# A change to a kernel

A Trainium2 kernel in raw Bass. Each change is traced through the code before it is run; then its result is given, and at the end why.

## The inputs

From the reference program:

~~~python
kernel_name = 'mk_conv_seq_d2_conv_nchw512_r2_c64233'
~~~

The reference program's inputs, by name, type and shape:

~~~text
x: float32 [8, 256, 48, 48]
L0_conv_Wk: float32 [256, 256]
L0_conv_bk: float32 [256]
L0_conv_Wq: float32 [256, 256]
L0_conv_bq: float32 [256]
L0_conv_Wv: float32 [256, 256]
L0_conv_bv: float32 [256]
L0_conv_Wp: float32 [256, 256]
L0_conv_bp: float32 [256]
L1_conv_w_qkv: float32 [768, 256]
L1_conv_w_dw: float32 [768, 1, 5, 5]
L1_conv_w_pw: float32 [96, 8, 8]
L1_conv_w_proj: float32 [256, 512]
L1_conv_bn_gamma: float32 [256]
L1_conv_bn_beta: float32 [256]
~~~

## The kernel

This version passes the check below. Parts that the changes do not touch are left out, as marked.

~~~python
from contextlib import ExitStack
import concourse.bass as bass
from concourse import mybir
from concourse.alu_op_type import AluOpType as ALU
ACT = mybir.ActivationFunctionType
F32 = mybir.dt.float32
F32R = mybir.dt.float32r
AX = mybir.AxisListType
P = 128
NIMG, C, H, W = 8, 256, 48, 48
HW = H * W
CT = C // P
CHUNK = 8 * W
NCH = HW // CHUNK
HEADS0, HD0 = 8, 32
PAIR = 2 * P
NPAIR = HW // PAIR
DIM, SCALE5 = 8, 5
NU = 6
PARTS = (1, 2, 1, 2, 0, 0)
HALVES = (0, 0, 1, 1, 0, 1)
EPS_ATT, EPS_BN = 1e-15, 1e-5
NG = 8
PY, PX = H // 2, W // 4
PLANE = PY * PX
ROW = PX + 1
PADDED = (PY + 1) * ROW
COLUMNS = (2, 3, 0, 1)
NB = 16
HB = NB // 2
KROWS = 3
OUTS = DIM * NG
WINDOW = PY * ROW
DT, AG = -(-NG * PADDED // P), HW // (2 * P)
DG = -(-DT // 2)
QPAD = DT * P
PRODUCTS = ((0, 0, 0), (0, 1, 0), (2, 0, 1), (2, 1, 1))
SEG = (0, None, DG, 2 * DG)
NTR = 2 * DG
SPIN = HW // 2
SPINS = [[lane // 16 * 16 + 2 * k + lane % 2 for lane in range(32)] for k in range(DIM)]
def slot_of(product):
    _, source, half = PRODUCTS[product]
    return 2 * source + half
def wait_count(eng, sem, value):
    if isinstance(value, int) and value <= 0:
        return
    eng.wait_ge(sem, value)
def settle(eng, value):
    return value if isinstance(value, int) else eng.snap(value)
def image_of(array, i):
    return array[i] if isinstance(i, int) else array[bass.ds(i, 1)].rearrange("o p c t -> p (o c) t")
def cut(array, *shapes):
    pieces, first = [], 0
    for shape in shapes:
        size = 1
        for n in shape:
            size *= n
        names = "abc"[:len(shape)]
        pieces.append(array[:, first:first + size].rearrange(
            f"p ({' '.join(names)}) -> p {' '.join(names)}", **{k: n for k, n in zip(names, shape)}))
        first += size
    return pieces
def phase_l0(nc, dram, sem):
    with ExitStack() as ctx:
        def sb(name, shape, dtype=F32):
            return ctx.enter_context(nc.sbuf_tensor(name, shape, dtype))
        def ps(name, shape):
            return ctx.enter_context(nc.psum_tensor(name, shape, F32))
        xs = sb("xs", [P, 2, CT, HW])
        xhi = sb("xhi", [P, 2, CT, HW], F32R)
        xlo = sb("xlo", [P, 2, CT, HW], F32R)
        wkqv = sb("wkqv", [P, CT, 3 * C])
        whi = sb("whi", [P, CT, 3 * C], F32R)
        wlo = sb("wlo", [P, CT, 3 * C], F32R)
        wp = sb("wp", [P, CT, C])
        bqv = sb("bqv", [P, 2, C])
        bkp = sb("bkp", [P, 2, CT])
        ident = sb("ident0", [P, P])
        mask32 = sb("mask32", [P, P])
        keys = sb("keys", [P, CT, HW])
        nmax = sb("nmax", [P, CT])
        ksum = sb("ksum", [P, CT])
        rk = sb("rk", [P, CT])
        vT = sb("vT", [P, HW // P, C])
        ekT = sb("ekT", [P, 2, 2, C])
        ctxm = sb("ctxm", [P, CT, P])
        qs = sb("qs", [P, NPAIR, 2, HEADS0, HD0])
        qmx = sb("qmx", [P, 2, 2 * HEADS0])
        qsm = sb("qsm", [P, 2, 2 * HEADS0])
        qrc = sb("qrc", [P, 2, 2 * HEADS0])
        mthi = sb("mthi", [P, CT, C], F32R)
        mtlo = sb("mtlo", [P, CT, C], F32R)
        qnhi = sb("qnhi", [P, 2, CT, PAIR], F32R)
        qnlo = sb("qnlo", [P, 2, CT, PAIR], F32R)
        kx = ps("kx", [P, 2, 512])
        qv = ps("qv", [P, 4, 512])
# ... lines 98 to 103 stand in the diff
            sem(f"l0_{n}") for n in (
                "w_in wkqv_in w_hi w_lo x_in0 x_in1 x_out0 x_out1 hi_ready lo_ready k_filled k_freed nmax_ready exp_done "
                "qv_filled v_done q_added e_filled e_freed ctx_step ctx_masked rk_ready m_filled mthi_ready mtlo_ready qnlo_ready q_maxed "
                "q_shifted q_exp q_summed q_recip q_ready x_filled x1_done").split())
        x_in, x_out = (x_in0, x_in1), (x_out0, x_out1)
        NW = 5
        NE = 2 * NPAIR
        NK = CT * NCH
        PIECES = 4
        PIECE = HW // PIECES
        x_first = [sem(f"l0_x_first{s}") for s in range(PIECES)]
        def piece(array, par, s):
            return array[:, par, :, s * PIECE:(s + 1) * PIECE]
        def split_input(eng, par, it):
            eng.wait_ge(x_in[1 - par], (it + 1) * 16)
            return 1 - par
        block = ctx.enter_context(nc.Block())
        @block.sync
        def _(sp):
            sp.dma_start(wkqv[:], dram["wkqv"]).then_inc(wkqv_in, 16)
            for s in range(PIECES):
                sp.dma_start(piece(xs, 0, s), dram["x"][0][:, :, s * PIECE:(s + 1) * PIECE]).then_inc(x_first[s], 16)
            for dst, name in ((wp, "wp"), (bqv, "bqv"), (bkp, "bkp"), (ident, "ident"), (mask32, "mask32")):
                sp.dma_start(dst[:], dram[name]).then_inc(w_in, 16)
            sp.dma_start(xs[:, 1], dram["x"][1]).then_inc(x_in[1], 16)
            for it in range(0, NIMG // 2 - 1):
                for par in range(2):
                    written = settle(sp, (2 * it + par + 1) * NPAIR)
                    stored = settle(sp, (it + 1) * 16)
                    here = settle(sp, 2 * it + par)
                    there = settle(sp, 2 * it + par + 2)
                    sp.wait_ge(x1_done, written)
                    sp.dma_start(image_of(dram["x1"], here),
                                 xs[:, par]).then_inc(x_out[par], 16)
                    sp.wait_ge(x_out[par], stored)
                    sp.dma_start(xs[:, par], image_of(dram["x"], there)).then_inc(x_in[par], 16)
            for par in range(2):
                n = NIMG - 2 + par
                sp.wait_ge(x1_done, (n + 1) * NPAIR)
                sp.dma_start(dram["x1"][n], xs[:, par]).then_inc(x_out[par], 16)
            for par in range(2):
# ... lines 145 to 151 stand in the diff
                (lhi, llo), (rhi, rlo) = left, right
                nc.tensor.matmul(out, lhi, rhi, start=start, stop=False, skip_group_check=True)
                nc.tensor.matmul(out, lhi, rlo, start=False, stop=False, skip_group_check=True)
                return nc.tensor.matmul(out, llo, rhi, start=False, stop=stop, skip_group_check=True)
            def image(n, par):
                def x_part(kc, first, size):
                    return tuple(x[:, par, kc, first:first + size] for x in (xhi, xlo))
                def w_part(kc, first, size):
# ... lines 160 to 165 stand in the diff
                        pe.wait_ge(k_freed, n * NK + g - 1)
                    for kc in range(CT):
                        mm = product3(kx[:, (g + 1) % 2, :CHUNK], w_part(kc, m * P, P), x_part(kc, c * CHUNK, CHUNK),
                                      kc == 0, kc == CT - 1)
                    mm.then_inc(k_filled, 1)
# ... lines 171 to 176 stand in the diff
                                          w_part(kc, C, 2 * C), kc == 0, kc == CT - 1)
                    mm.then_inc(qv_filled, 1)
                def turn_keys(g):
                    if g == 0:
                        pe.wait_ge(exp_done, (n + 1) * CT)
                    wait_count(pe, e_freed, n * NE + g - 1)
                    if g < 2:
                        wait_count(pe, qnlo_ready, n * NPAIR)
                    for t in range(2):
                        for h in range(CT):
                            mm = nc.tensor.transpose(ebank(g)[:, t, h * P:(h + 1) * P],
                                                     keys[:, h, (2 * g + t) * P:(2 * g + t + 1) * P], ident[:])
                    mm.then_inc(e_filled, 1)
                def context(g):
                    pe.wait_ge(e_freed, n * NE + g + 1)
                    pe.wait_ge(v_done, n * NPAIR + g + 1)
                    if g == 0:
                        pe.wait_ge(k_freed, (n + 1) * NK)
                    for t in range(2):
                        for h in range(CT):
                            mm = nc.tensor.matmul(kx[:, 0, h * P:(h + 1) * P],
                                                  vT[:, 2 * g + t, h * P:(h + 1) * P],
                                                  ekT[:, g % 2, t, h * P:(h + 1) * P],
                                                  start=(g == 0 and t == 0 and h == 0),
                                                  stop=(g == NPAIR - 1 and t == 1), skip_group_check=True)
                    mm.then_inc(ctx_step, 1)
                def turn_queries(g):
                    k = NPAIR + g
                    pe.wait_ge(q_ready, n * NPAIR + g + 1)
                    pe.wait_ge(e_freed, n * NE + k - 1)
                    if g >= 2:
                        pe.wait_ge(qnlo_ready, n * NPAIR + g - 1)
                    for t in range(2):
                        for h in range(CT):
                            src = qs[:, g, t, 4 * h:4 * h + 4, :].rearrange("p a b -> p (a b)")
                            mm = nc.tensor.transpose(ebank(k)[:, h, t * P:(t + 1) * P], src, ident[:])
                    mm.then_inc(e_filled, 1)
# ... lines 214 to 234 stand in the diff
                        turn_keys(g - 2)
                    if g >= 3:
                        context(g - 3)
                for g in range(NPAIR - 2, NPAIR):
                    turn_keys(g)
                    context(g - 1)
                turn_queries(0)
                context(NPAIR - 1)
# ... lines 243 to 254 stand in the diff
            for it in range(1, NIMG // 2):
                for par in range(2):
                    image(2 * it + par, par)
        @block.scalar
        def _(act):
            act.wait_ge(wkqv_in, 16)
            nc.scalar.copy(whi[:], wkqv[:]).then_inc(w_hi, 1)
            def high(par, s):
                nc.scalar.copy(piece(xhi, par, s), piece(xs, par, s)).then_inc(hi_ready, 1)
            for s in range(PIECES):
                act.wait_ge(x_first[s], 16)
                high(0, s)
            act.wait_ge(w_in, 16 * NW)
            def image(n, par, it, nxt):
                def exponentials(g):
                    act.wait_ge(e_filled, n * NE + g + 1)
                    wait_count(act, ctx_step, n * NPAIR + g - 1)
                    nc.scalar.copy(ekT[:, g % 2], ebank(g)).then_inc(e_freed, 1)
                def exp_q(g):
                    act.wait_ge(q_shifted, n * NPAIR + g + 1)
                    nc.scalar.activation(qs[:, g], qs[:, g], ACT.Exp).then_inc(q_exp, 1)
                wait_count(act, e_filled, n * NE)
                for g in range(NK):
                    m, c = g // NCH, g % NCH
                    act.wait_ge(k_filled, n * NK + g + 1)
                    nc.scalar.activation(keys[:, m, c * CHUNK:(c + 1) * CHUNK], kx[:, (g + 1) % 2, :CHUNK],
                                         ACT.Identity, bias=bkp[:, 0, m:m + 1]).then_inc(k_freed, 1)
                wait_count(act, rk_ready, n)
                for m in range(CT):
                    act.wait_ge(nmax_ready, n * CT + m + 1)
                    nc.scalar.activation(keys[:, m, :], keys[:, m, :], ACT.Exp, bias=nmax[:, m:m + 1],
                                         accum_out=ksum[:, m:m + 1]).then_inc(exp_done, 1)
                for g in range(NPAIR):
# ... lines 288 to 297 stand in the diff
                    act.wait_ge(e_filled, n * NE + NPAIR + g + 1)
                    wait_count(act, x_filled, n * NPAIR + (g - 1 if g >= 2 else 0))
                    nc.scalar.copy(qnhi[:, g % 2], ebank(NPAIR + g)).then_inc(e_freed, 1)
                for g in range(2):
                    queries(g)
                act.wait_ge(m_filled, n + 1)
                act.wait_ge(rk_ready, n + 1)
# ... lines 305 to 311 stand in the diff
            for par in range(2):
                image(par, par, 0, True)
            for it in range(1, NIMG // 2 - 1):
                for par in range(2):
                    image(2 * it + par, par, it, True)
            for par in range(2):
                image(NIMG - 2 + par, par, NIMG // 2 - 1, par == 0)
        @block.gpsimd
        def _(pool):
            def low(n, par, s):
# ... lines 322 to 329 stand in the diff
                    qh = qs[:, g].rearrange("p t h d -> p (t h) d")
                    nc.gpsimd.tensor_tensor(qh, qh, qrc[:, g % 2].rearrange("p (h o) -> p h o", o=1).to_broadcast(
                        [P, 2 * HEADS0, HD0]), ALU.mult).then_inc(q_ready, 1)
                if nxt:
                    for s in range(PIECES):
                        low(n + 1, 1 - par, s)
            for par in range(2):
                image(par, par, True)
            for it in range(1, NIMG // 2 - 1):
                for par in range(2):
                    image(2 * it + par, par, True)
            for par in range(2):
                image(NIMG - 2 + par, par, par == 0)
        @block.vector
# ... lines 344 to 349 stand in the diff
                    dve.wait_ge(qv_filled, n * NPAIR + g + 1)
                    if g == 0:
                        wait_count(dve, ctx_step, n * NPAIR)
                    nc.vector.tensor_tensor(vT[:, 2 * g:2 * g + 2, :], qv[:, 2 * (g % 2):2 * (g % 2) + 2, C:2 * C],
                                            bqv[:, 1:2, :].to_broadcast([P, 2, C]), ALU.add).then_inc(v_done, 1)
                def shift_q(g):
                    if g == 0:
                        wait_count(dve, e_filled, n * NE)
                    q = qs[:, g].rearrange("p t h d -> p t (h d)")
                    qh = qs[:, g].rearrange("p t h d -> p (t h) d")
                    nc.vector.tensor_tensor(q, qv[:, 2 * (g % 2):2 * (g % 2) + 2, 0:C],
                                            bqv[:, 0:1, :].to_broadcast([P, 2, C]), ALU.add).then_inc(q_added, 1)
                    dve.wait_ge(q_added, n * NPAIR + g + 1)
                    nc.vector.tensor_reduce(qmx[:, g % 2], qh, AX.X, ALU.max).then_inc(q_maxed, 1)
                    dve.wait_ge(q_maxed, n * NPAIR + g + 1)
                    nc.vector.tensor_tensor(qh, qh, qmx[:, g % 2].rearrange("p (h o) -> p h o", o=1).to_broadcast(
                        [P, 2 * HEADS0, HD0]), ALU.subtract).then_inc(q_shifted, 1)
                def sum_q(g):
                    qh = qs[:, g].rearrange("p t h d -> p (t h) d")
                    dve.wait_ge(q_exp, n * NPAIR + g + 1)
                    nc.vector.tensor_reduce(qsm[:, g % 2], qh, AX.X, ALU.add).then_inc(q_summed, 1)
                    dve.wait_ge(q_summed, n * NPAIR + g + 1)
                    wait_count(dve, q_ready, n * NPAIR + g - 1)
                    nc.vector.reciprocal(qrc[:, g % 2], qsm[:, g % 2]).then_inc(q_recip, 1)
                def low_q(g):
                    dve.wait_ge(e_freed, n * NE + NPAIR + g + 1)
                    wait_count(dve, x_filled, n * NPAIR + (g - 1 if g >= 2 else 0))
                    nc.vector.tensor_tensor(qnlo[:, g % 2], ebank(NPAIR + g), qnhi[:, g % 2].bitcast(F32),
                                            ALU.subtract).then_inc(qnlo_ready, 1)
                def add_x(g):
                    dve.wait_ge(x_filled, n * NPAIR + g + 1)
                    for m in range(CT):
                        xt = xs[:, par, m, g * PAIR:(g + 1) * PAIR]
                        last = nc.vector.scalar_tensor_tensor(out=xt, in0=kx[:, g % 2, m * PAIR:(m + 1) * PAIR],
                                                              scalar=bkp[:, 1, m:m + 1], in1=xt,
                                                              op0=ALU.add, op1=ALU.add)
                    last.then_inc(x1_done, 1)
                wait_count(dve, exp_done, n * CT)
                for m in range(CT):
                    dve.wait_ge(k_freed, n * NK + (m + 1) * NCH)
                    nc.vector.tensor_reduce(nmax[:, m:m + 1], keys[:, m, :], AX.X, ALU.max,
                                            negate=True).then_inc(nmax_ready, 1)
                for g in range(NPAIR):
                    values(g)
                    shift_q(g)
                    if g >= 1:
                        sum_q(g - 1)
                sum_q(NPAIR - 1)
                dve.wait_ge(exp_done, (n + 1) * CT)
                wait_count(dve, mthi_ready, n * CT)
                wait_count(dve, mtlo_ready, n * CT)
                nc.vector.reciprocal(rk[:], ksum[:]).then_inc(rk_ready, 1)
                dve.wait_ge(ctx_step, (n + 1) * NPAIR)
                nc.vector.tensor_tensor(ctxm[:], kx[:, 0, 0:CT * P].rearrange("p (h k) -> p h k", h=CT),
                                        mask32[:].rearrange("p (o k) -> p o k", o=1).to_broadcast([P, CT, P]),
                                        ALU.mult).then_inc(ctx_masked, 1)
# ... lines 406 to 414 stand in the diff
                    if 1 <= g < NPAIR - 1:
                        low_q(g + 1)
                    add_x(g)
            for par in range(2):
                image(par, par)
            for it in range(1, NIMG // 2):
                for par in range(2):
                    image(2 * it + par, par)
def phase_l1(nc, dram, sem, bnst, q, x1, work, early):
    with ExitStack() as ctx:
        def sb(name, shape, dtype=F32):
            return ctx.enter_context(nc.sbuf_tensor(name, shape, dtype))
        def ps(name, shape):
            return ctx.enter_context(nc.psum_tensor(name, shape, F32))
        wqkv = sb("wqkv", [P, CT, NU, P])
        wproj = sb("wproj", [P, 4, C])
        taps = sb("taps", [P, 2, NB, DIM + KROWS * NG])
        wc = sb("wc", [P, NB, KROWS, DIM, NG])
        ident = sb("ident1", [P, P])
        mask8 = sb("mask8", [P, 2, P])
        headsel = sb("headsel", [P, 2, 2, 32])
        spread = sb("spread", [P, 2, 4, P], F32R)
        qpad, rep, kva, stage, vkraw = cut(work, (2, QPAD), (2, NB * PADDED + ROW), (2, HW), (2, HB // 2, PLANE), (2, P + 1))
        rcp = work[:, 5 * CT * HW:5 * CT * HW + 2 * CHUNK]
        kvT = sb("kvT", [P, 2, 2, 2, P + 1])
        vkm = sb("vkm", [P, 2, P])
        vkmT = sb("vkmT", [P, 2, P])
        dsel = sb("dsel", [P, 4, 2, 32])
        mt = sb("mt1", [P, 4, C])
        rhi = sb("rhi", [P, 2, CHUNK], F32R)
        rlo = sb("rlo", [P, 2, CHUNK], F32R)
        spun = sb("spun", [P, 2, SPIN])
        sums = sb("sums", [P, 2, DIM])
        vkd = sb("vkd", [P, 2, DIM + 1])
        pj = ps("pj", [P, 2, 512])
        cv = ps("cv", [P, 2, 512])
        tr = ps("tr", [P, 2, 512])
        vk = ps("vk", [P, 512])
        ao = ps("ao", [P, 512])
        (w_in, w_first, taps_in0, taps_in1, x_in, zeroed, ones_set, wc_ready, pj_filled, pj_freed, rep_in0, rep_in1,
         padded_out0, padded_out1, cv_filled, cv_freed, lay_stored0, lay_stored1, lay_stored2, lay_stored3, lay_done0, lay_done1, lay_done2, lay_done3, spun_ready, spun_summed, vkd_ready, tr_filled, tr_freed, vk_step, vk_freed,
         vkm_ready, dsel_ready, sa_filled, sa_freed, sb_filled, sb_freed, den_filled, den_freed, r_ready,
         bc_filled, bc_freed, q_copied, rhi_ready, rlo_ready, spread_ready, y_filled, y_freed, bn_done, y_out) = (
            sem(f"l1_{n}") for n in (
                "w_in w_first taps_in0 taps_in1 x_in zeroed ones_set wc_ready pj_filled pj_freed rep_in0 rep_in1 "
                "padded_out0 padded_out1 cv_filled cv_freed lay_stored0 lay_stored1 lay_stored2 lay_stored3 lay_done0 lay_done1 lay_done2 lay_done3 spun_ready spun_summed vkd_ready tr_filled tr_freed vk_step vk_freed "
                "vkm_ready dsel_ready sa_filled sa_freed sb_filled sb_freed den_filled den_freed r_ready "
                "bc_filled bc_freed q_copied rhi_ready rlo_ready spread_ready y_filled y_freed bn_done y_out").split())
        taps_in = (taps_in0, taps_in1)
        rep_in, padded_out = (rep_in0, rep_in1), (padded_out0, padded_out1)
        lay_stored, lay_done = ((lay_stored0, lay_stored1), (lay_stored2, lay_stored3)), ((lay_done0, lay_done1), (lay_done2, lay_done3))
        NFIRST, NW = 1, 5
        last_image = NIMG - 1
        NDEN = NCH // 2
        NREP, NLAY = 16, 16
        Y_CHUNKS = {1: (0, 1), 2: (2, 3), 3: (4, 5)}
        SPREADS = {(0, 5): range(0, 2), (0, 6): range(2, 5), (0, 7): range(5, 8),
                   **{(1, j): range(8 + 2 * j, 10 + 2 * j) for j in range(NG)}}
        spread_raw = stage.rearrange("p h j n -> p (h j n)")[:, 0:8 * P].rearrange("p (c j h) -> p c j h", c=2, j=4)
        def inner(b, plane):
            first = plane * PADDED + ROW
            return qpad[:, b, first:first + WINDOW].rearrange("p (r c) -> p r c", c=ROW)[
                :, :, (0 if plane % 4 >= 2 else 1):(PX if plane % 4 >= 2 else PX + 1)]
        def reps_at(i, u):
            return (NU // 2 * i + u // 2 + 1) * NREP
        def laid_at(i, u):
            return (NU // 2 * i + u // 2 + 1) * NLAY
        def tiles_of(p, g):
            return range(min(2, DT - 2 * g) if PRODUCTS[p][1] == 0 else 2)
        def raw_slot(p):
            return 1 if p == 2 else 0
        def groups_of(p):
            return DG if PRODUCTS[p][1] == 0 else AG
        def bc_bank(i, k):
            return (cv if i is last_image and k % 4 >= 2 else tr)[:, k % 2]
        def y_bank(k):
            return (cv if k % 4 < 2 else tr)[:, k % 2]
        def shares(groups, first, last):
            return [range(groups * max(0, min(c, last) - first) // (last - first),
                          groups * max(0, min(c + 1, last) - first) // (last - first)) for c in range(NG)]
# ... lines 495 to 498 left out
        def _(sp):
# ... lines 500 to 503 left out
            sp.dma_start(spread_raw, dram["spread"]).then_inc(w_in, 16)
            for dst, name in ((wproj, "wproj"), (ident, "ident"), (mask8, "mask8"), (headsel, "headsel")):
                sp.dma_start(dst[:], dram[name]).then_inc(w_in, 16)
# ... lines 507 to 536 left out
            def image(i, nxt):
                for u in range(NU):
                    if u + 2 < NU or nxt:
# ... lines 540 to 547 left out
                    if u == 3 and nxt:
                        sp.wait_ge(pj_filled, i * (NU * NG) + NU * NG)
                        sp.dma_start(x1[:], dram["x1"][i + 1]).then_inc(x_in, 16)
                    if u + 2 < NU or nxt:
# ... lines 552 to 555 left out
            def store_y(at, chunks):
                span = slice(chunks[0] * CHUNK, (chunks[-1] + 1) * CHUNK)
# ... lines 558 to 576 left out
        def _(pe):
            pe.wait_ge(w_first, 16 * NFIRST)
            def project(i, u, chunks=range(NG)):
                if u == 0:
                    pe.wait_ge(x_in, 16 * i + 16)
                for c in chunks:
                    g = i * (NU * NG) + u * NG + c
                    wait_count(pe, pj_freed, g - 1)
                    for kc in range(CT):
                        mm = nc.tensor.matmul(pj[:, c % 2, :PLANE], wqkv[:, kc, u, :],
                                              x1[:, kc, c * PLANE:(c + 1) * PLANE],
                                              start=(kc == 0), stop=(kc == CT - 1))
                    mm.then_inc(pj_filled, 1)
            def convolve(i, u, j):
# ... lines 591 to 597 left out
                for dy in range(KROWS):
                    for b in range(2):
                        first = (2 * j + b) * PADDED + dy * ROW
                        window = rep[:, u % 2, first:first + WINDOW].rearrange("p (r c) -> p r c", c=ROW)[:, :, 0:PX]
                        mm = nc.tensor.matmul(cv[64 * b:64 * b + 64, j % 2, :PLANE],
                                              wc[:, 2 * j + b, dy].rearrange("p c o -> p (c o)"), window,
                                              start=(dy == 0), stop=(dy == KROWS - 1), skip_group_check=True)
                mm.then_inc(cv_filled, 1)
            def product(i, p, groups):
# ... lines 607 to 609 left out
                def step(g):
# ... lines 611 to 614 left out
                    for t in tiles_of(p, g):
                        mm = nc.tensor.matmul(vk[:, 0:P + 1], kvT[:, g % 2, 0, t, 0:P], kvT[:, g % 2, 1, t, :],
                                              start=(g == 0 and t == 0), stop=(g == last and t == tiles_of(p, g)[-1]))
                    mm.then_inc(vk_step, 1)
                for g in groups:
# ... lines 620 to 628 left out
                    for t in tiles_of(p, g):
                        for kv in range(2):
                            first = (2 * g + t) * P
                            src = (kva if source else qpad)[:, kv, first:first + P]
                            mm = nc.tensor.transpose(tr[:, g % 2, (2 * kv + t) * P:(2 * kv + t + 1) * P], src, ident[:])
                    mm.then_inc(tr_filled, 1)
# ... lines 635 to 642 left out
            def project_product(i, p):
                pe.wait_ge(sa_freed, 4 * i + p + 1)
                wait_count(pe, sb_freed, 4 * i + p)
                nc.tensor.matmul(ao[:, P:P + C], vkmT[:, p % 2, :], wproj[:, slot_of(p), :],
                                 start=True, stop=True, skip_group_check=True).then_inc(sb_filled, 1)
            def denominators(i, d):
# ... lines 649 to 658 left out
                for e in range(2):
                    for j in range(4):
                        c = 2 * d + e
                        mm = nc.tensor.matmul(ao[32 * j:32 * j + 32, 0:CHUNK], dsel[:, j, e, :],
                                              q[:, j, c * CHUNK:(c + 1) * CHUNK], start=(e == 0), stop=(e == 1),
                                              skip_group_check=True)
                mm.then_inc(den_filled, 1)
            def spread_out(i, ks):
                for k in ks:
# ... lines 668 to 678 left out
                    nc.tensor.matmul(bc_bank(i, k)[:, :CHUNK], spread[:, c % 2, j, :], rhi[:, d % 2, :],
                                     start=True, stop=False)
                    nc.tensor.matmul(bc_bank(i, k)[:, :CHUNK], spread[:, c % 2, j, :], rlo[:, d % 2, :],
                                     start=False, stop=True).then_inc(bc_filled, 1)
            def output(i, chunks, u):
# ... lines 684 to 687 left out
                for c in chunks:
                    for m in range(CT):
# ... lines 690 to 692 left out
                        for j in range(4):
                            mm = nc.tensor.matmul(y_bank(k)[:, :CHUNK], mt[:, j, m * P:(m + 1) * P],
                                                  q[:, j, c * CHUNK:(c + 1) * CHUNK], start=(j == 0), stop=(j == 3))
                        mm.then_inc(y_filled, 1)
            def image(i, prev, nxt):
                for u in range(NU):
# ... lines 699 to 724 left out
                    for c in range(NG):
                        if u + 2 < NU or nxt:
# ... lines 727 to 739 left out
            pe.wait_ge(w_in, 16 * NW)
# ... lines 741 to 754 left out
        def _(act):
# ... lines 756 to 781 left out
            def convolve(i, u, j):
# ... lines 783 to 785 left out
                nc.scalar.activation(stage[:, j // 4, j % 4], cv[:, j % 2, :PLANE], ACT.Copy if PARTS[u] == 2 else ACT.Relu
# ... lines 787 to 803 left out
            def round_reciprocals(i, d):
                act.wait_ge(r_ready, i * NDEN + d + 1)
                wait_count(act, bc_filled, 4 * NCH * i + (8 if d == 2 else 0))
                nc.scalar.copy(rhi[:, d % 2, :], rcp[:, (d % 2) * CHUNK:(d % 2 + 1) * CHUNK]).then_inc(rhi_ready, 1)
# ... lines 808 to 810 left out
            def project_product(i, p):
# ... lines 812 to 814 left out
                nc.scalar.copy(mt[:, slot_of(p), :], ao[:, P:P + C]).then_inc(sb_freed, 1)
            def output(i, chunks):
                for c in chunks:
                    for m in range(CT):
                        act.wait_ge(y_filled, 2 * NCH * i + 2 * c + 2)
                        nc.scalar.copy(q[:, 2 + m, c * CHUNK:(c + 1) * CHUNK], y_bank(2 * c + m)[:, :CHUNK]
                                       ).then_inc(y_freed, 1)
            def image(i, prev, nxt):
                for u in range(NU):
# ... lines 824 to 847 left out
                    for c in range(NG):
                        if u + 2 < NU or nxt:
# ... lines 850 to 863 left out
            act.wait_ge(w_in, 16 * NW)
# ... lines 865 to 875 left out
        def _(pool):
# ... lines 877 to 879 left out
            pool.wait_ge(w_in, 16 * NW)
# ... lines 881 to 910 left out
            def attend(i, ds):
                for d in ds:
                    pool.wait_ge(rhi_ready, i * NDEN + d + 1)
                    wait_count(pool, bc_filled, 4 * NCH * i + (8 if d == 2 else 0))
                    nc.gpsimd.tensor_tensor(rlo[:, d % 2, :], rcp[:, (d % 2) * CHUNK:(d % 2 + 1) * CHUNK],
                                            rhi[:, d % 2, :].bitcast(F32), ALU.subtract).then_inc(rlo_ready, 1)
# ... lines 917 to 938 left out
        def _(dve):
            def spin(i, p, share):
                first = (2 * i + p // 2) * 16
                kc, vc = kva[:, 0], kva[:, 1]
# ... lines 943 to 946 left out
                def turn(t):
                    piece = slice(t // DIM * SPIN, (t // DIM + 1) * SPIN)
                    wait_count(dve, spun_summed, first + t - 1)
                    nc.vector.stream_shuffle(spun[:, t % 2], vc[:, piece], SPINS[t % DIM]).then_inc(spun_ready, 1)
                def add(t):
                    piece = slice(t // DIM * SPIN, (t // DIM + 1) * SPIN)
                    out = (sums[:, 0] if t < DIM else sums[:, 1])[:, t % DIM:t % DIM + 1]
                    dve.wait_ge(spun_ready, first + t + 1)
                    nc.vector.scalar_tensor_tensor(out=spun[:, t % 2], in0=kc[:, piece], scalar=1.0, in1=spun[:, t % 2],
# ... lines 956 to 962 left out
                if share[-1] == 15:
                    wait_count(dve, dsel_ready, 4 * (i - 1) + p + 1)
                    nc.vector.tensor_reduce(vkd[:, p // 2, DIM:DIM + 1], kc, AX.X, ALU.add)
                    dve.wait_ge(spun_summed, first + 16)
                    nc.vector.tensor_tensor(vkd[:, p // 2, 0:DIM], sums[:, 0], sums[:, 1], ALU.add).then_inc(vkd_ready, 1)
            def reciprocals(i, d):
                dve.wait_ge(den_filled, i * NDEN + d + 1)
                wait_count(dve, rlo_ready, i * NDEN + (1 if d == 2 else 0))
                r = rcp[:, (d % 2) * CHUNK:(d % 2 + 1) * CHUNK]
                nc.vector.tensor_scalar(r, ao[:, 0:CHUNK], EPS_ATT, None, ALU.add).then_inc(den_freed, 1)
                dve.wait_ge(den_freed, i * NDEN + d + 1)
                nc.vector.reciprocal(r, r).then_inc(r_ready, 1)
            def normalize(i, ks):
                for k in ks:
                    c, j = k // 4, k % 4
                    dve.wait_ge(bc_filled, 4 * NCH * i + k + 1)
                    qc = q[:, j, c * CHUNK:(c + 1) * CHUNK]
                    nc.vector.tensor_tensor(qc, qc, bc_bank(i, k)[:, :CHUNK], ALU.mult).then_inc(bc_freed, 1)
            def statistics(i, chunks):
                for c in chunks:
                    for m in range(CT):
                        dve.wait_ge(y_freed, 2 * NCH * i + 2 * c + m + 1)
                        nc.vector.bn_stats(bnst_at(i, m, c), q[:, 2 + m, c * CHUNK:(c + 1) * CHUNK]).then_inc(bn_done, 1)
# ... lines 986 to 1018 left out
def phase_out(nc, dram, sem, bnst, q, x1, early):
    with ExitStack() as ctx:
# ... lines 1021 to 1058 left out
        def _(act):
# ... lines 1060 to 1062 left out
            for k in range(NIMG):
# ... lines 1064 to 1066 left out
                for m in range(CT):
                    last = nc.scalar.activation(y[:, m], y[:, m], ACT.Identity, bias=sh[:, m:m + 1], scale=sc[:, m:m + 1])
                last.then_inc(scaled, 1)
        @block.vector
        def _(dve):
# ... lines 1072 to 1088 left out
            nc.vector.tensor_tensor(sh[:], gb[:, 1], t0[:], ALU.subtract).then_inc(stat, 1)
# ... lines 1090 to 1093 left out
def build(nc, dram):
    with ExitStack() as ctx:
# ... lines 1096 to 1101 left out
        work = ctx.enter_context(nc.sbuf_tensor("work", [P, 5 * CT * HW + 2 * CHUNK], F32))
# ... lines 1103 to 1107 left out
def layouts(inputs):
# ... lines 1109 to 1116 left out
    out["wkqv"] = wkqv.reshape(CT, P, 3 * C).transpose(1, 0, 2)
    out["wp"] = a["L0_conv_Wp"].T.reshape(CT, P, C).transpose(1, 0, 2)
    out["bqv"] = np.broadcast_to(np.stack([a["L0_conv_bq"], a["L0_conv_bv"]]), (P, 2, C))
# ... lines 1120 to 1146 left out
    wproj = a["L1_conv_w_proj"].T.reshape(2, 2, P, C)
# ... lines 1148 to 1154 left out
def kernel(**inputs):
# ... lines 1156 to 1172 left out
    return _np.ascontiguousarray(got.transpose(0, 2, 1, 5, 3, 6, 4)).reshape(NIMG, C, H, W)
~~~

## The check

Each version is built for the chip and then run in the instruction-level simulator with its race detector on. The run must end, and the outputs must be finite and agree with the reference within bounds. A version can fail by a data race, a semaphore race, a deadlock, NaN or inf, wrong values, a read of memory that it has not written, or a refusal by the build. The simulator fills memory that was never written with NaN and refuses most reads of bytes that still belong to an earlier tile.

## Change 1, to the kernel above

~~~diff
--- before.py
+++ after.py
@@ -98,6 +98,8 @@
         ep = ps("ep", [P, 2, 512])
         def ebank(n):
             return ep[:, n % 2, :].rearrange("p (t c) -> p t c", t=2)
+        def mbank(h):
+            return kx[:, 1, 0:C] if h == 0 else qv[:, 2, 0:C]
         (w_in, wkqv_in, w_hi, w_lo, x_in0, x_in1, x_out0, x_out1, hi_ready, lo_ready, k_filled, k_freed, nmax_ready, exp_done,
          qv_filled, v_done, q_added, e_filled, e_freed, ctx_step, ctx_masked, rk_ready, m_filled, mthi_ready, mtlo_ready, qnlo_ready, q_maxed,
          q_shifted, q_exp, q_summed, q_recip, q_ready, x_filled, x1_done) = (
@@ -145,7 +147,6 @@
                 sp.wait_ge(x_out[par], 16 * NIMG // 2)
         @block.tensor
         def _(pe):
-            pe.wait_ge(w_in, 16 * NW)
             pe.wait_ge(w_hi, 1)
             pe.wait_ge(w_lo, 1)
             def product3(out, left, right, start, stop):
@@ -160,6 +161,10 @@
                     return tuple(w[:, kc, first:first + size] for w in (whi, wlo))
                 def key_group(g):
                     m, c = g // NCH, g % NCH
+                    if n == 0 and m == 0:
+                        pieces = -(-(c + 1) * CHUNK // PIECE)
+                        pe.wait_ge(hi_ready, pieces)
+                        pe.wait_ge(lo_ready, pieces)
                     if g < 2:
                         wait_count(pe, x1_done, n * NPAIR - 1 + g)
                     else:
@@ -171,6 +176,8 @@
                 def token_major(g):
                     wait_count(pe, v_done, n * NPAIR + g - 1)
                     wait_count(pe, q_added, n * NPAIR + g - 1)
+                    if g == 1:
+                        wait_count(pe, mtlo_ready, n * CT)
                     for t in range(2):
                         for kc in range(CT):
                             mm = product3(qv[:, 2 * (g % 2) + t, :], x_part(kc, (2 * g + t) * P, P),
@@ -214,21 +221,25 @@
                 def x1_group(g):
                     pe.wait_ge(e_freed, n * NE + NPAIR + g + 1)
                     pe.wait_ge(qnlo_ready, n * NPAIR + g + 1)
-                    if g == 0:
-                        pe.wait_ge(mthi_ready, (n + 1) * CT)
-                        pe.wait_ge(mtlo_ready, (n + 1) * CT)
                     if g >= 2:
                         pe.wait_ge(x1_done, n * NPAIR + g - 1)
-                    for m in range(CT):
-                        for kc in range(CT):
+                    for kc in range(CT):
+                        if g == 0:
+                            pe.wait_ge(mthi_ready, n * CT + kc + 1)
+                            pe.wait_ge(mtlo_ready, n * CT + kc + 1)
+                        for m in range(CT):
                             mm = product3(kx[:, g % 2, m * PAIR:(m + 1) * PAIR],
                                           tuple(a[:, kc, m * P:(m + 1) * P] for a in (mthi, mtlo)),
-                                          tuple(a[:, g % 2, kc, :] for a in (qnhi, qnlo)), kc == 0, kc == CT - 1)
+                                          tuple(a[:, g % 2, kc, :] for a in (qnhi, qnlo)), kc == 0 and m == 0,
+                                          kc == CT - 1)
                     mm.then_inc(x_filled, 1)
-                pe.wait_ge(hi_ready, (n + 1) * PIECES)
-                pe.wait_ge(lo_ready, (n + 1) * PIECES)
+                if n:
+                    pe.wait_ge(hi_ready, (n + 1) * PIECES)
+                    pe.wait_ge(lo_ready, (n + 1) * PIECES)
                 for g in range(NK):
                     key_group(g)
+                if n == 0:
+                    pe.wait_ge(w_in, 16 * NW)
                 for g in range(NPAIR):
                     token_major(g)
                     if g >= 2:
@@ -243,12 +254,12 @@
                 turn_queries(1)
                 pe.wait_ge(ctx_masked, n + 1)
                 for h in range(CT):
-                    mm = nc.tensor.matmul(kx[:, 1, h * C:(h + 1) * C], ctxm[:, h], wp[:, h],
+                    mm = nc.tensor.matmul(mbank(h), ctxm[:, h], wp[:, h],
                                           start=True, stop=True, skip_group_check=True)
                 mm.then_inc(m_filled, 1)
                 for g in range(NPAIR):
-                    if 1 <= g < NPAIR - 1:
-                        turn_queries(g + 1)
+                    if g < NPAIR - 2:
+                        turn_queries(g + 2)
                     x1_group(g)
             for par in range(2):
                 image(par, par)
@@ -288,10 +299,10 @@
                     if g >= 2:
                         exponentials(g - 2)
                     exp_q(g)
-                    if nxt and 5 <= g < 5 + PIECES:
-                        if g == 5:
+                    if nxt and 3 <= g < 3 + PIECES:
+                        if g == 3:
                             wait_count(act, qv_filled, n * NPAIR)
-                        high(split_input(act, par, it), g - 5)
+                        high(split_input(act, par, it), g - 3)
                 for g in range(NPAIR - 2, NPAIR):
                     exponentials(g)
                 def queries(g):
@@ -305,7 +316,7 @@
                 wait_count(act, mtlo_ready, n * CT)
                 wait_count(act, x_filled, n * NPAIR)
                 for h in range(CT):
-                    nc.scalar.activation(mthi[:, h], kx[:, 1, h * C:(h + 1) * C], ACT.Copy, scale=rk[:, h:h + 1]
+                    nc.scalar.activation(mthi[:, h], mbank(h), ACT.Copy, scale=rk[:, h:h + 1]
                                          ).then_inc(mthi_ready, 1)
                 for g in range(2, NPAIR):
                     queries(g)
@@ -322,8 +333,6 @@
                 pool.wait_ge(hi_ready, n * PIECES + s + 1)
                 nc.gpsimd.tensor_tensor(piece(xlo, par, s), piece(xs, par, s), piece(xhi, par, s).bitcast(F32),
                                         ALU.subtract).then_inc(lo_ready, 1)
-            for s in range(PIECES):
-                low(0, 0, s)
             def image(n, par, nxt):
                 for g in range(NPAIR):
                     pool.wait_ge(q_recip, n * NPAIR + g + 1)
@@ -344,6 +353,10 @@
         def _(dve):
             dve.wait_ge(w_hi, 1)
             nc.vector.tensor_tensor(wlo[:], wkqv[:], whi[:].bitcast(F32), ALU.subtract).then_inc(w_lo, 1)
+            for s in range(PIECES):
+                dve.wait_ge(hi_ready, s + 1)
+                nc.vector.tensor_tensor(piece(xlo, 0, s), piece(xs, 0, s), piece(xhi, 0, s).bitcast(F32),
+                                        ALU.subtract).then_inc(lo_ready, 1)
             dve.wait_ge(w_in, 16 * NW)
             def image(n, par):
                 def values(g):
@@ -406,9 +419,9 @@
                 low_q(0)
                 low_q(1)
                 dve.wait_ge(rk_ready, n + 1)
-                dve.wait_ge(mthi_ready, (n + 1) * CT)
                 for h in range(CT):
-                    nc.vector.scalar_tensor_tensor(out=mtlo[:, h], in0=kx[:, 1, h * C:(h + 1) * C], scalar=rk[:, h:h + 1],
+                    dve.wait_ge(mthi_ready, n * CT + h + 1)
+                    nc.vector.scalar_tensor_tensor(out=mtlo[:, h], in0=mbank(h), scalar=rk[:, h:h + 1],
                                                    in1=mthi[:, h].bitcast(F32), op0=ALU.mult, op1=ALU.subtract
                                                    ).then_inc(mtlo_ready, 1)
                 for g in range(NPAIR):
~~~

### Trace

1. Hunks in order.
 - `mbank(h)`: a name for kx bank 1 columns 0:256 (h=0) or qv bank 2 columns 0:256 (h=1).
 - PE loses its top `w_in` wait.
 - `key_group` gains `hi_ready`/`lo_ready` waits for n=0, m=0.
 - `token_major(1)` gains a `mtlo_ready` wait.
 - `x1_group`: kc becomes the outer loop, waits are per kc, and start is given once per bank.
 - The image head makes the hi/lo wait conditional on `n`, and puts `w_in` after the key groups of image 0.
 - The m matmuls write `mbank(h)`; `turn_queries(g + 2)` now runs one trip earlier.
 - ACT's `high` moves to g=3..6; ACT reads `mbank(h)`.
 - Pool loses `low(0,0,s)`; DVE takes it over with the same `lo_ready` increments.
 - DVE's mtlo waits per h and reads `mbank(h)`.
 Constants: NPAIR=9, NE=18, NCH=6, NK=12, CT=2, PIECE=576, CHUNK=384.

2. qv bank 2, before the write. `token_major(g)` uses banks 2*(g%2)+t, so bank 2 belongs to odd g, last g=7. Its readers are `values(7)` and the first instruction of `shift_q(7)`, both on DVE. Can the h=1 matmul overwrite them? PE has passed `pe.wait_ge(ctx_masked, n + 1)`. DVE issues that product after `dve.wait_ge(q_added, n * NPAIR + g + 1)` for every g, and PE's `context(8)` waited `v_done` at 9n+9. Both readers have finished.

3. qv bank 2, after the reads. The next writer is `token_major(1)` of image n+1, now under `wait_count(pe, mtlo_ready, n * CT)`. For image 1 that is 2: both mtlo instructions of image 0. Each of those waited on `mthi_ready` for its h, so ACT's read is covered too. `token_major(0)` touches banks 0 and 1 only.

4. kx bank 1. m for h=0 writes it after `context(0)` waited `k_freed` at 12(n+1), so the key groups have been read out. The next writer is `x1_group(1)`, after `x1_group(0)` waited for `mtlo_ready` 2n+2. Then key group 0 of the next image, bank (0+1)%2=1, waits x1_done 9(n+1)-1, which covers `add_x(7)`, the last use of bank 1.

5. Is there a PSUM collision between ACT and DVE? DVE's h=0 waits `mthi_ready` 2n+1, and at that moment ACT may be reading h=1. The Trainium skill's PSUM page makes two engines in one bank and quadrant an error, reads included. Here one is kx bank 1 and the other qv bank 2, different banks. For h=1 DVE waits 2n+2, when ACT has left. PE meanwhile may start `x1_group(0)` in kx bank 0, whose last reader was the ctxm product that PE waited for; `turn_queries(2)` goes to ep. No bank is shared.

6. `m_filled` hangs on the h=1 matmul alone. Does it cover h=0? The Trainium skill's TensorE page says matmuls complete in program order, so it does.

7. `x1_group` flags. Order is (kc0,m0), (kc0,m1), (kc1,m0), (kc1,m1), three matmuls each; start only on the first of all. By the Trainium skill's PSUM rules `first_mm` clears the bits of the whole 2 KiB bank in the written quadrants, here all four. So m1's first matmul finds clear bits in columns 256:512 and overwrites, and its next two add. At kc=1 both halves have their bits set and add. No second start clears m0's partial sums. For m=1 `start` is False at kc=0, consistent with this. The product is right.

8. `x1_group(0)` waits: kc=0 needs `mthi_ready`, `mtlo_ready` 2n+1 and reads only `mthi[:,0]`, `mtlo[:,0]`; kc=1 needs 2n+2. The slices `a[:, kc, ...]` match. For g≥1 the waits stand behind already.

9. Reordered `turn_queries`: deadlock or overwritten ep? At g=0, `turn_queries(2)` waits e_freed 18n+10 (ACT `queries(0)`) and qnlo_ready 9n+1 (`low_q(0)`); both come before anything that depends on x1. Bank (9+2)%2=1 is that of query 0, so both its readers are done. At g=2, `turn_queries(4)` needs `queries(2)` and `low_q(2)`, each waiting x_filled 9n+1, from `x1_group(0)`, already issued. DVE runs `low_q(2)` after `add_x(0)`, which needs the same count. At g=6, `turn_queries(8)` needs `queries(6)`, `low_q(6)`: x_filled 9n+5, that is `x1_group(4)`; DVE's preceding `add_x(4)` needs it too. `x1_group(5)` is already issued. Queries made: 0, 1, then 2..8, nine in all. No cycle.

10. Piece waits for image 0. The expression parses as minus floor of minus (c+1)*384/576: c=0..5 gives 1,2,2,3,4,4. Ends 384, 768, 1152, 1536, 1920, 2304 lie within 576, 1152, 1152, 1728, 2304, 2304. The m=1 groups and token_major follow c=5, so all four pieces are there. For n≥1 the full wait at the head remains.

11. Removed `w_in`. Key groups read whi, wlo, xhi, xlo; `w_hi` and `w_lo` waits remain. First use of ident is in `turn_keys(0)`, of wp in the m matmuls, both after the re-placed wait. ACT's bias bkp is behind its own `w_in` wait.

12. DVE's new subtractions. xs piece s: `hi_ready` s+1 follows ACT's `x_first[s]` wait. The instruction has the form of the wlo one: SBUF operands, all from partition 0, so the two inputs share a quadrant. DVE waits on ACT, whose four copies need only DMA, so no cycle. xlo pieces still being written are disjoint from the columns PE reads.

13. `lo_ready` now has two incrementing engines. Could Pool's meet a wait meant for DVE's? Pool's first `low(1,1,s)` comes after `q_recip` 1..9, which needs qv_filled, which PE gives only after seeing `lo_ready` 4. So DVE's four are ordered ahead. Pool's overwrite of xlo half 0 for image 2 waits `hi_ready`, which ACT raises after qv_filled 9; PE's reads of image 0 are over.

14. `high` at g=3..6. Its guard moved along: `if g == 3` waits qv_filled 9n, freeing the other xhi half. `split_input` waits x_in for image n+1; SP loads it after x1_done 9n, image n-1 only, whose ACT work is all earlier in program order. No cycle. Can these `hi_ready` increments reach an earlier wait? `exp_q(3)` needs q_shifted, hence PE past the current image's hi and lo waits; Pool's current `low` is behind `lo_ready`. Ordered.

15. Weighing. The riskiest new access is h=1 in qv bank 2; `ctx_masked` closes it ahead and the `mtlo_ready` wait in `token_major(1)` behind. Flags, waits and the earlier transposes hold for first, middle and last trips. Lines left out around the changes could hide little that bears on these. The forecast is a pass.

Verdict before the run: it passes the check (chance of passing: 91 in 100).

### Result

The version passed the check.

## Why change 1 passed

A near version failed with a data race:

~~~text
PsumBankConflict: PSUM bank conflict (core 0): DVE READ(kx) and the earlier Activation READ(kx) both use PSUM bank 1, partitions 0-31, and nothing orders them: the earlier instruction is Activation instruction #45 and engine DVE is only synchronized with Activation instructions through #44.
Prior Instruction I-4325 : ACT Activation out=[dt.float32r@mthi_set+256:[[512, 128], [1, 256]]] in=[dt.float32@kx_set+768:[[1024, 128], [1, 256]], 0, dt.float32@rk_set+1:[[2, 128], [1, 1]], 0] func=ActivationFunctionType.Copy  update:S[l0_mthi_ready]++1
[cut]
~~~

From that version to this one (the hunks that bear on the fault; one other is left out):

~~~diff
--- before.py
+++ after.py
@@ -99,4 +99,6 @@
         def ebank(n):
             return ep[:, n % 2, :].rearrange("p (t c) -> p t c", t=2)
+        def mbank(h):
+            return kx[:, 1, 0:C] if h == 0 else qv[:, 2, 0:C]
         (w_in, wkqv_in, w_hi, w_lo, x_in0, x_in1, x_out0, x_out1, hi_ready, lo_ready, k_filled, k_freed, nmax_ready, exp_done,
          qv_filled, v_done, q_added, e_filled, e_freed, ctx_step, ctx_masked, rk_ready, m_filled, mthi_ready, mtlo_ready, qnlo_ready, q_maxed,
@@ -175,4 +177,6 @@
                     wait_count(pe, v_done, n * NPAIR + g - 1)
                     wait_count(pe, q_added, n * NPAIR + g - 1)
+                    if g == 1:
+                        wait_count(pe, mtlo_ready, n * CT)
                     for t in range(2):
                         for kc in range(CT):
@@ -250,5 +255,5 @@
                 pe.wait_ge(ctx_masked, n + 1)
                 for h in range(CT):
-                    mm = nc.tensor.matmul(kx[:, 1, h * C:(h + 1) * C], ctxm[:, h], wp[:, h],
+                    mm = nc.tensor.matmul(mbank(h), ctxm[:, h], wp[:, h],
                                           start=True, stop=True, skip_group_check=True)
                 mm.then_inc(m_filled, 1)
@@ -312,5 +317,5 @@
                 wait_count(act, x_filled, n * NPAIR)
                 for h in range(CT):
-                    nc.scalar.activation(mthi[:, h], kx[:, 1, h * C:(h + 1) * C], ACT.Copy, scale=rk[:, h:h + 1]
+                    nc.scalar.activation(mthi[:, h], mbank(h), ACT.Copy, scale=rk[:, h:h + 1]
                                          ).then_inc(mthi_ready, 1)
                 for g in range(2, NPAIR):
@@ -417,5 +422,5 @@
                 for h in range(CT):
                     dve.wait_ge(mthi_ready, n * CT + h + 1)
-                    nc.vector.scalar_tensor_tensor(out=mtlo[:, h], in0=kx[:, 1, h * C:(h + 1) * C], scalar=rk[:, h:h + 1],
+                    nc.vector.scalar_tensor_tensor(out=mtlo[:, h], in0=mbank(h), scalar=rk[:, h:h + 1],
                                                    in1=mthi[:, h].bitcast(F32), op0=ALU.mult, op1=ALU.subtract
                                                    ).then_inc(mtlo_ready, 1)
~~~

The easiest place to break is DVE's earlier start. `dve.wait_ge(mthi_ready, n * CT + h + 1)` lets the h=0 `mtlo` instruction begin once ACT has finished only its first `mthi` copy, so ACT may still be reading h=1.

The deciding rule is stated by the Trainium skill's PSUM page and by the message: two engines must not use one bank and quadrant unordered, even when both only read, at disjoint columns. In the near version both halves lay in kx bank 1. Its message names ACT reading `kx_set+768` with `rk_set+1`, which is 512+256, the h=1 half. DVE had synchronised only through #44, one short of #45. The DVE read is likely the h=0 `mtlo` instruction.

Here `return kx[:, 1, 0:C] if h == 0 else qv[:, 2, 0:C]` puts the halves in different banks, and the matmul, ACT and DVE all use `mbank(h)`. For h=1 DVE waits 2n+2, after ACT's last read. In the earlier kernel, `dve.wait_ge(mthi_ready, (n + 1) * CT)` before the loop kept the engines apart.

The borrowed bank is safe as well. `ctx_masked` and `v_done` order the old readers before the write, and `wait_count(pe, mtlo_ready, n * CT)` in `token_major(1)` holds its next writer until both `mtlo` instructions are done.

On a chip. No chip run of this version is shown, and a pass in the simulator leaves that open.

The trace in hindsight. The forecast was right. Step 5 decided it: DVE's h=0 read may overlap ACT's h=1 read, and they fall in kx bank 1 and qv bank 2. Steps 2 and 3 closed the loan of qv bank 2 on both sides.

The recount agrees for the piece counts 1,2,2,3,4,4, e_freed 18n+10, x_filled 9n+5 and the `mtlo_ready` value 2 for image 1. The pass settles, for the simulator, the doubts on transpose order, the mixed `lo_ready` increments and the late `w_in` wait. Step 15 set aside left-out lines, but no deciding claim rested on them.

To carry over. When one wait for all halves of a PSUM result is split into a wait per half, check that the halves lie in different banks, since two unordered reads by ACT and DVE in one bank and quadrant conflict. If a half moves to a borrowed bank, check the bank's earlier readers and its next writer.
